# A change to a kernel

A Trainium2 kernel in raw Bass. Each change is traced through the code before it is run; then its result is given, and at the end why.

## The inputs

From the reference program:

~~~python
kernel_name = 'mk_macaron_d2_jaxref_r8_45e3f5'
~~~

The reference program's inputs, by name, type and shape:

~~~text
L0_attn_x: float32 [1, 1024, 256]
L0_attn_Wq: float32 [256, 256]
L0_attn_bq: float32 [256]
L0_attn_Wk: float32 [256, 256]
L0_attn_bk: float32 [256]
L0_attn_Wv: float32 [256, 256]
L0_attn_bv: float32 [256]
L0_attn_Wo: float32 [256, 256]
L0_attn_bo: float32 [256]
L0_ffn_gate_w: float32 [2, 256]
L0_ffn_w_gate: float32 [2, 1024, 256]
L0_ffn_w_up: float32 [2, 1024, 256]
L0_ffn_w_down: float32 [2, 256, 1024]
L1_attn_in_proj_w: float32 [1344, 256]
L1_attn_conv_w: float32 [768, 1, 4]
L1_attn_conv_b: float32 [768]
L1_attn_dt_bias: float32 [64]
L1_attn_A_log: float32 [64]
L1_attn_D: float32 [64]
L1_attn_norm_w: float32 [512]
L1_attn_out_proj_w: float32 [256, 512]
L1_ffn_rw1: float32 [256, 128]
L1_ffn_rw2: float32 [128, 8]
L1_ffn_w1: float32 [8, 256, 1024]
L1_ffn_b1: float32 [8, 1024]
L1_ffn_w2: float32 [8, 1024, 256]
L1_ffn_b2: float32 [8, 256]
~~~

## The kernel

This version passes the check below. Parts that the changes do not touch are left out, as marked.

~~~python
from contextlib import ExitStack
import concourse.bass as bass
from concourse import mybir
F32 = mybir.dt.float32
F16 = mybir.dt.float16
BF16 = mybir.dt.bfloat16
I32 = mybir.dt.int32
U32 = mybir.dt.uint32
ALU = mybir.AluOpType
ACT = mybir.ActivationFunctionType
AX = mybir.AxisListType
P = 128
T = 1024
D = 256
NT = T // P
KD = D // P
FF = 1024
CF = FF // P
E0, E1 = 2, 8
TOP1, TOP2 = 1, 2
NB0 = T * TOP1 // P + E0 - 1
NB1 = T * TOP2 // P + E1 - 1
BANK = 512
# ... lines 24 to 31 left out
        self.sem, self.base = sem, base
# ... lines 33 to 36 left out
        self.eng, self.sem, self.n = eng, sem, 0
# ... lines 38 to 43 left out
        self.tensor, self.size, self.at = tensor, size, 0
    def take(self, shape, dt, parts=P):
        n = 1
        for s in shape:
            n *= s
        width = {F32: 4, I32: 4, U32: 4, F16: 2, BF16: 2}[dt]
        size = (n * width + 31) // 32 * 32
        assert self.at + size <= self.size, ("region is full", self.at + size, self.size)
        ap = self.tensor[0:parts, self.at // 4:(self.at + size) // 4]
        if dt != F32:
            ap = ap.bitcast(dt)
        self.at += size
        ap = ap[:, 0:n]
        if len(shape) > 1:
            names = "abcd"[:len(shape)]
            ap = ap.rearrange(f"p ({' '.join(names)}) -> p {' '.join(names)}", **dict(zip(names, shape)))
        return ap
# ... lines 61 to 71 left out
def layernorm_stage(c, src, XN, stored=None):
    s_st = c.sem("ln_st", NT)
# ... lines 74 to 82 left out
    order, ready, combine = src["order"], src["ready"], src["combine"]
    tok = lambda t: slice(t * P, (t + 1) * P)
    def dve(eng):
        for i in range(NT + 2):
            if i < NT and combine:
                combine[0](eng, i)
            if 1 <= i <= NT:
                t = order[i - 1]
                eng.wait_ge(*s_st(i))
                eng.bn_aggr(mv[:, t, :], stats[:, t, :]).then_inc(s_ag.sem, 1)
            if i < NT:
                t = order[i]
                for part in combine[1:]:
                    part(eng, i)
                eng.wait_ge(*ready(i))
                eng.bn_stats(stats[:, t, :], X[:, t, :]).then_inc(s_st.sem, 1)
            if i >= 2:
                eng.wait_ge(*s_hi(i - 1))
                eng.tensor_tensor(XTl[:, :, tok(order[i - 2])], pst(i - 2), XTh[:, :, tok(order[i - 2])],
                                  ALU.subtract).then_inc(s_lo.sem, 1)
            if 1 <= i <= NT:
                t = order[i - 1]
# ... lines 105 to 107 left out
    def pool(eng):
        for i, t in enumerate(order):
# ... lines 110 to 115 left out
    def act(eng):
        for i in range(NT):
            eng.wait_ge(*s_tps(i + 1))
            eng.activation(XTh[:, :, tok(order[i])], pst(i), ACT.Copy).then_inc(s_hi.sem, 1)
            if stored is not None:
                stored(eng, order[i])
    def pe(eng):
        for i in range(NT):
# ... lines 124 to 126 left out
            for k in range(KD):
                ins = eng.transpose(pst(i)[:, k, :], XN[:, order[i], k * P:(k + 1) * P], c.ident[:, :])
            ins.then_inc(s_tps.sem, 1)
    return dict(dve=dve, act=act, pe=pe, pool=pool, xn=s_xn, hi=s_hi, lo=s_lo)
def split_weights(c, jobs, stage, hi_engine=None, lo_engine=None, after=None):
    chunks = []
    for src, hi, lo in jobs:
        n = src.shape[1]
        w = min(n, stage.shape[2])
        for a in range(0, n, w):
            chunks.append((src, hi, lo, a, min(w, n - a)))
# ... lines 138 to 141 left out
    def sync(eng):
        for i, (src, hi, lo, a, w) in enumerate(chunks):
# ... lines 144 to 148 left out
    def hi_part(eng):
        for i, (src, hi, lo, a, w) in enumerate(chunks):
# ... lines 151 to 159 left out
    def lo_step(eng, i):
        src, hi, lo, a, w = chunks[i]
        eng.wait_ge(*s_hi(i + 1))
        eng.tensor_tensor(lo[:, a:a + w], stage[0:src.shape[0], i % 2, 0:w], hi[:, a:a + w],
# ... lines 164 to 167 left out
    def fetch(eng, i):
        src, hi, lo, a, w = chunks[i]
# ... lines 170 to 175 left out
    def chunk(eng, i):
        eng.wait_ge(*s_in[i % 2](16 * (i // 2 + 1)))
        src, hi, lo, a, w = chunks[i]
# ... lines 179 to 189 left out
def first_weights(c, A, raw, router, router_raw, mats):
# ... lines 191 to 194 left out
    def sync(eng):
        for i, (src, hi, lo) in enumerate(mats):
            for j in range(4):
                at = slice(j * size // 4, (j + 1) * size // 4)
# ... lines 199 to 203 left out
    def act(eng):
        for i, (src, hi, lo) in enumerate(mats):
            eng.wait_ge(*s_in[i](64))
            eng.activation(hi, raw[:, i, :], ACT.Copy).then_inc(s_hi.sem, 1)
    def dve(eng):
        for i, (src, hi, lo) in enumerate(mats):
            eng.wait_ge(*s_hi(i + 2))
            eng.tensor_tensor(lo, raw[:, i, :], hi, ALU.subtract).then_inc(s_lo.sem, 1)
    return dict(sync=sync, router_dve=router_dve, act=act, dve=dve, done=s_lo, count=1 + len(mats))
def moe_stage(c, src, E, TOPK, NB, gated, W, region, meanwhile=None, weights_act=None, weights_dve=None, weights_sync=None):
    XN = region.take([NT, D], F32)
# ... lines 215 to 217 left out
    L = layernorm_stage(c, src, XN, stored)
    order = src["order"]
# ... lines 220 to 223 left out
    ex = region.take([NT, E], F32)
# ... lines 225 to 228 left out
    wk = region.take([TOPK, NT], F32)
# ... lines 230 to 237 left out
    before = region.take([E], F32)
# ... lines 239 to 248 left out
    at = region.at
    h = region.take([2, FF], F32)
    end = region.at
    region.at = at
# ... lines 253 to 255 left out
    region.at = end
# ... lines 257 to 262 left out
    if not gated:
        hid = region.take([T], F32)
# ... lines 265 to 267 left out
        coefT = region.take([T], F32, parts=2 * E)
    n = lambda name, total: c.sem("moe_" + name, total)
    s_hid = n("hid", 0 if gated else T // BANK)
    s_hida = n("hida", 0 if gated else T // BANK)
    s_lg = n("lg", 1)
    s_d = n("d", 1)
    s_ex = n("ex", 1)
# ... lines 275 to 302 left out
    s_xd = c.sem("x_rows", NT)
    s_cf = n("cf", 0 if gated else 1)
    s_cft = n("cft", 0 if gated else 1)
    s_cfc = n("cfc", 0 if gated else T // BANK)
    s_bt = n("bt", 0 if gated else NT)
    s_bts = n("bts", 0 if gated else NT)
    HALVES = T // BANK
    def pe(eng):
        L["pe"](eng)
        for ready in W["router_ready"]:
            eng.wait_ge(*ready)
        if gated:
            for n, t in enumerate(order):
                eng.wait_ge(*L["lo"](n + 1))
                tok = slice(t * P, (t + 1) * P)
                i = 0
                for k in range(KD):
                    for a, b in ((c.XTh, W["gh"]), (c.XTh, W["gl"]), (c.XTl, W["gh"])):
                        ins = eng.matmul(c.bank(5)[:, t * E:(t + 1) * E], a[:, k, tok], b[:, k, :],
# ... lines 322 to 324 left out
        else:
            for s in range(HALVES):
                eng.wait_ge(*L["lo"]((s + 1) * NT // HALVES))
                tok = slice(s * BANK, (s + 1) * BANK)
                i = 0
                for k in range(KD):
                    for a, b in ((W["r1h"], c.XTh), (W["r1l"], c.XTh), (W["r1h"], c.XTl)):
                        ins = eng.matmul(c.bank(s), a[:, k, :], b[:, k, tok], start=(i == 0), stop=(i == 3 * KD - 1))
# ... lines 333 to 343 left out
        for m, todo in enumerate(counts):
            for i, (k, t) in enumerate(todo):
# ... lines 346 to 349 left out
        for t in range(NT):
            out = c.bank(5)[:, NE + t * E:NE + (t + 1) * E]
            todo = [(c.before16, k, t) for k in range(TOPK)] + [(c.ones16, k, u) for u in range(t) for k in range(TOPK)]
            for i, (m, k, u) in enumerate(todo):
# ... lines 354 to 370 left out
        def first(b, p):
# ... lines 372 to 376 left out
            for m, (wh, wl) in enumerate(mats):
                for s in range(FF // BANK):
                    out = c.bank(2 * m + s) if gated else c.bank(2 * p + s)
                    i = 0
                    for k in range(KD):
                        at = bass.ds(e * (KD * FF) + (k * FF + s * BANK), BANK)
# ... lines 383 to 410 left out
        if not gated:
            eng.wait_ge(*s_yi(1))
            for m in range(4):
                ins = eng.matmul(c.bank(m), c.XTh[:, 0, 0:P], c.XTh[:, 0, 0:BANK], start=True, stop=True)
            ins.then_inc(s_pr.sem, 1)
        for ready in W["block_ready"]:
            eng.wait_ge(*ready)
# ... lines 418 to 448 left out
    def act(eng):
        L["act"](eng)
        if not gated:
            W["bias_act"](eng)
            for s in range(HALVES):
                eng.wait_ge(*s_hid(s + 1))
                eng.activation(hid[:, s * BANK:(s + 1) * BANK], c.bank(s), ACT.Gelu).then_inc(s_hida.sem, 1)
        eng.wait_ge(*s_d(1))
        eng.activation(ex[:, :, :], lg[:, :, :], ACT.Exp).then_inc(s_ex.sem, 1)
# ... lines 458 to 498 left out
        if not gated:
            eng.wait_ge(*s_cft(1))
            for s in range(HALVES):
                eng.activation(coefT[:, s * BANK:(s + 1) * BANK], c.bank(2 + s)[0:2 * E, :], ACT.Copy).then_inc(s_cfc.sem, 1)
    def dve(eng):
        L["dve"](eng)
# ... lines 505 to 513 left out
        ins = eng.tensor_tensor(mk[:, 0, :, :], cand[:, :, :], over_e(sm[:, :, 1]), ALU.is_equal)
# ... lines 515 to 524 left out
        eng.wait_ge(*s_ex(1))
        link(eng.tensor_reduce(ssum[:, 0, :], ex[:, :, :], AX.X, ALU.add))
        link(eng.reciprocal(wk[:, 0, :], ssum[:, 0, :]))
# ... lines 528 to 554 left out
        if TOPK == 2:
            link(eng.tensor_scalar(spare[:, :], c.bank(3)[:, 0:NB], T + 0.5, -float(T), ALU.is_gt, ALU.mult))
# ... lines 557 to 564 left out
        if TOPK == 2:
            link(eng.tensor_tensor(tmp[:, :, :], mk[:, 1, :, :], ex[:, :, :], ALU.mult))
            link(eng.tensor_reduce(ssum[:, 1, :], tmp[:, :, :], AX.X, ALU.add))
            link(eng.tensor_tensor(wk[:, 1, :], ssum[:, 1, :], wk[:, 0, :], ALU.mult))
        link(eng.tensor_scalar(wkh[:, :, :], wk[:, :, :], 0.5, None, ALU.mult))
        if not gated:
            eng.tensor_scalar(act_e[:, :, :], c.bank(5)[:, 2 * NE:2 * NE + 2 * E].rearrange("p (k e) -> p k e", e=E), 0.5, None, ALU.is_gt)
            for k in range(TOPK):
                ins = eng.tensor_tensor(t4[:, k, :, :], mk[:, k, :, :], over_e(wk[:, k, :]), ALU.mult)
            link(ins)
            eng.tensor_tensor(coef[:, :, E:2 * E], t4[:, 0, :, :], t4[:, 1, :, :], ALU.add)
            for k in range(TOPK):
                ins = eng.tensor_tensor(t4[:, k, :, :], over_e(wk[:, k, :]), t4[:, k, :, :], ALU.subtract)
# ... lines 578 to 627 left out
    def combine_first(eng, t):
# ... lines 629 to 631 left out
        ins = eng.scalar_tensor_tensor(c.X[:, t, :], yg[t][:, 0, :], wkh[:, 0, t:t + 1], c.X[:, t, :], ALU.mult, ALU.add)
        ins.then_inc(s_xd.sem if TOPK == 1 else s_add.sem, 1)
    def combine_second(eng, t):
        eng.wait_ge(*s_add(t + 1))
        eng.scalar_tensor_tensor(c.X[:, t, :], yg[t][:, 1, :], wkh[:, 1, t:t + 1], c.X[:, t, :], ALU.mult, ALU.add)\
            .then_inc(s_xd.sem, 1)
    def pool(eng):
        L["pool"](eng)
# ... lines 640 to 680 left out
    def sync(eng):
# ... lines 682 to 685 left out
        rows = c.y_dram[1:1 + T * TOPK, :].rearrange("(k t p) d -> t p k d", k=TOPK, t=NT)
        for t in range(NT):
            eng.dma_start(yg[t], rows[t]).then_inc(s_yg[t].sem, 16)
    return dict(pe=pe, act=act, dve=dve, pool=pool, sync=sync, done=s_xd, count=NT, order=list(range(NT)),
                ready=lambda i: s_xd(i + 1), combine=[combine_first, combine_second][:TOPK])
# ... lines 691 to 734 left out
                        col = 2 * (a * E1 + e)
                        ins = eng.matmul(c.bank(6)[:, col:col + 2], w[:, at:at + P], gz[:, e, j, :], start=(i == 0), stop=(i == 2 * CF - 1))
                        i += 1
        ins.then_inc(s_c.sem, 1)
        eng.wait_ge(*s_ct(1))
    def bias_turn(eng):
        for a in range(KD):
            ins = eng.transpose(c.bank(7)[0:E1, a * P:(a + 1) * P], cbT[:, a, :], c.ident[:, :])
        ins.then_inc(s_cr.sem, 1)
    def bias_dve(eng):
        eng.wait_ge(*s_c(1))
        sums = c.bank(6)[:, 0:2 * KD * E1].rearrange("p (a e l) -> p a e l", a=KD, l=2)
        eng.tensor_reduce(cbT[:, :, :], sums, AX.X, ALU.add).then_inc(s_ct.sem, 1)
    def bias_add(eng):
        eng.wait_ge(*s_cr(1))
        eng.tensor_tensor(cb[0:E1, :], c.bank(7)[0:E1, 0:D], b2s, ALU.add).then_inc(s_cb.sem, 1)
    stage_ = dict(sync=sync)
    W = dict(r1h=rr_h, r1l=rr_l, r2=rw2, router_ready=[w1_split["done"](1), s_in(64)], first=[(w1_h, w1_l)], second=(w2_h, w2_l),
             block_ready=[w1_split["done"](w1_split["count"]), s_w2(64)], cb=cb, b1=A["b1row"],
             bias_pe=bias_pe, bias_act=bias_act, bias_dve=bias_dve, bias_pool=bias_pool, bias_turn=bias_turn, bias_add=bias_add, bias_done=s_cb(1))
    return stage_, W
QK_ROWS = 3 * DK
MAX_ROW = QK_ROWS
W2_COLS = E1 * CF * D + KD * (INTER + 2 * STATE + INTER + NH)
CHUNKS = 20
W2_CHUNK = 960
# ... lines 761 to 773 stand in the diff
        mats[m] = tuple(region.take([k * D], F16) for _ in range(2))
        jobs.append((A[m], *mats[m]))
# ... lines 776 to 782 stand in the diff
    XN = region.take([NT, D], F32)
    region.at = at
    w2h = region.take([2, W2_CHUNK], F16)
    w2l = region.take([2, W2_CHUNK], F16)
    qs = region.take([STACKS, T], F16)
    ks = region.take([STACKS, T], F16)
    at = region.at
# ... lines 790 to 796 stand in the diff
    nt = region.take([BANK // 32, 32], F32)
    cx = region.take([BANK], F32)
    end = region.at
    region.at = at
    maskf = region.take([4, P], F32)
    bv = region.take([D], F32)
    region.at = end
    bias = region.take([2, KD], F32)
    bo = region.take([D], F32)
    mask = region.take([4, P], BF16)
    part = region.take([2, HALF, 2], F32)
    mh = region.take([2, 32], F16)
    mt = region.take([2, 32], F16)
    rc = region.take([BANK // 32], F32)
    zero32 = region.take([1], F32)
    L = layernorm_stage(c, src, XN)
    CH = c.XTh[:, :, :].rearrange("p k t -> p (k t)").rearrange("p (g q) -> p g q", q=BANK)
    CL = c.XTl[:, :, :].rearrange("p k t -> p (k t)").rearrange("p (g q) -> p g q", q=BANK)
    s_c = n("c", 16 * 4)
    s_m = n("m", 1)
    s_pj = n("pj", 8)
    s_ph = n("ph", 8)
    s_pl = n("pl", 8)
    s_pd = [n(f"pd{e}", 16 * 6) for e in range(KD)]
    s_v = n("v", NT)
    s_va = n("va", NT)
    s_ld = [n(f"ld{i}", 16 * 4 * ((PAIRS + STACKS - 1 - i) // STACKS)) for i in range(STACKS)]
    s_sm = n("sm", PAIRS * NM)
    s_mx = n("mx", PAIRS * NM)
# ... lines 826 to 835 stand in the diff
    s_cx = n("cx", PAIRS // 2)
    s_ch = n("ch", PAIRS // 2)
    s_cl = n("cl", PAIRS // 2)
    s_wi = [c.sem(f"alone_in{i}", 16 * CHUNKS // 2) for i in range(2)]
    s_wh = c.sem("split_hi", CHUNKS)
    s_wl = c.sem("split_lo", CHUNKS)
    s_ws = [n(f"ws{i}", 16 * 2 * CHUNKS // 2) for i in range(2)]
# ... lines 843 to 849 stand in the diff
        for m, dst in (("wq", qs), ("wk", ks)):
            for j in range(2):
                rows = A[m + "_dram"][:, (2 * p + j) * DK:(2 * p + j + 1) * DK, :]
                eng.dma_start(dst[64 * j:64 * j + QK_ROWS, slot, :], rows).then_inc(s_ld[slot].sem, 16)
    def sync(eng):
        eng.wait_ge(*src["done"](src["count"]))
        eng.dma_start(bias[:, :, :], A["bqk"].rearrange("p (a b) -> p a b", a=2)).then_inc(s_c.sem, 16)
        eng.dma_start(bv[:, :], A["bv"]).then_inc(s_c.sem, 16)
        eng.dma_start(bo[:, :], A["bo"]).then_inc(s_c.sem, 16)
        eng.dma_start(maskf[:, :, :], A["causal"].rearrange("p (a b) -> p a b", a=4)).then_inc(s_c.sem, 16)
        def max_rows(p, s):
# ... lines 861 to 873 stand in the diff
            if e == 0:
                eng.wait_ge(*s_pd[0](16 * 6))
                eng.wait_ge(*s_m(1))
                stacks(eng, 0)
        eng.wait_ge(*s_pd[1](16 * 6))
        for p in range(PAIRS):
# ... lines 880 to 900 stand in the diff
        for t in range(NT):
            if t >= 2:
                eng.wait_ge(*s_va(t - 1))
            i = 0
            for k in range(KD):
                for x, w in ((c.XTh, wh), (c.XTh, wl), (c.XTl, wh)):
                    ins = eng.matmul(c.bank(2 + t % 2)[:, 0:D], x[:, k, t * P:(t + 1) * P], w[:, k, :],
                                     start=(i == 0), stop=(i == 3 * KD - 1))
                    i += 1
            ins.then_inc(s_v.sem, 1)
        eng.wait_ge(*s_m(1))
        eng.wait_ge(*s_va(NT))
        eng.wait_ge(*s_pl(8))
        def maxima(p, n):
            u, b, w = M_PIECES[n]
            i, slot = p * NM + n, p % STACKS
            if n == 0:
                eng.wait_ge(*s_ld[slot](64 * (p // STACKS + 1)))
            if i >= 2:
                eng.wait_ge(*s_mx(i - 1))
            diag = b + w == (u + 1) * P
# ... lines 922 to 928 stand in the diff
                    for j in range(2):
                        rows = slice(64 * j, 64 * j + 64)
# ... lines 931 to 951 stand in the diff
                                     start=True, stop=not diag)
                    if last and not diag:
                        ins.then_inc(s_st.sem, 1)
                if diag:
                    for h in range(2):
                        for j in range(2):
                            rows, n = slice(64 * j, 64 * j + 64), 64 * (h + 1)
                            ins = eng.matmul(outs[j][:, off:off + n], mask[rows, h, :], mask[rows, 3, P - n:P],
                                             start=False, stop=(h == 1))
                            if last and h == 1:
# ... lines 962 to 994 stand in the diff
            i, last = 0, 3 * 4 - 1
            for g in range(4):
                for x, w in ((CH, wh), (CH, wl), (CL, wh)):
                    for s in range(2):
                        rows = slice(64 * s, 64 * s + 64)
                        ins = eng.matmul(c.bank(2 * (t % 2) + s)[:, 0:D], x[rows, g, t * P:(t + 1) * P], w[rows, g, :],
                                         start=(i == 0), stop=(i == last))
                    i += 1
            ins.then_inc(s_o.sem, 1)
            if t + 2 < HALF:
                eng.wait_ge(*s_xd(2 * t + 2))
    def act(eng):
        L["act"](eng)
        eng.wait_ge(*s_c(64))
        for j, (m, e, s) in enumerate(PROJ):
            eng.wait_ge(*s_pj(j + 1))
            b = 0 if m == "wq" else 1
            eng.activation(qk[m][0][:, e, s * BANK:(s + 1) * BANK], c.bank(j % 2), ACT.Identity, bias=bias[:, b, e:e + 1])\
                .then_inc(s_ph.sem, 1)
        eng.wait_ge(*s_pd[0](16 * 6))
# ... lines 1015 to 1028 stand in the diff
        link = c.dve_link
        eng.wait_ge(*s_c(64))
        eng.memset(zero32[:, :], 0.0)
        eng.memset(mh[:, :, :], 0.0)
        eng.tensor_copy(mask[:, 0:2, :], maskf[:, 0:2, :])
        eng.tensor_scalar(mask[:, 2:4, :], maskf[:, 2:4, :], NEG, None, ALU.mult)
        eng.memset(va[:, :, :, DK], 1.0)
        eng.wait_ge(*L["lo"](NT))
        eng.memset(c.bank(7), 0.0)
        for j in range(2):
            ins = eng.memset(ks[64 * j + 32:64 * j + 64, :, :], -1.0)
        ins.then_inc(s_m.sem, 1)
        for j, (m, e, s) in enumerate(PROJ):
            eng.wait_ge(*s_ph(j + 1))
            b = 0 if m == "wq" else 1
            tok = slice(s * BANK, (s + 1) * BANK)
            eng.scalar_tensor_tensor(qk[m][1][:, e, tok], c.bank(j % 2), bias[:, b, e:e + 1], qk[m][0][:, e, tok],
                                     ALU.add, ALU.subtract).then_inc(s_pl.sem, 1)
        for t in range(NT):
            eng.wait_ge(*s_v(t + 1))
            eng.tensor_tensor(va[:, t, :, 0:DK], c.bank(2 + t % 2)[:, 0:D].rearrange("p (h v) -> p h v", v=DK),
                              bv[:, :].rearrange("p (h v) -> p h v", v=DK), ALU.add).then_inc(s_va.sem, 1)
        def turn_maxima(p, s):
            if p:
                eng.wait_ge(*s_ms[s](16 * p))
            eng.transpose(mt[:, s, :], mh[:, s, :]).then_inc(s_mt.sem, 1)
        def maxima(p, n):
# ... lines 1056 to 1064 stand in the diff
            if n == HALF - 1:
                eng.wait_ge(*s_mx(i + 1))
                turn_maxima(p, 0)
            if n == NM - 1:
                eng.wait_ge(*s_mx(i + 1))
                eng.tensor_tensor(mh[:, 1, 0:2 * HALF].rearrange("p (j u) -> p j u", j=2), part[:, :, :, 0], part[:, :, :, 1],
                                  ALU.max).then_inc(s_mh.sem, 1)
                eng.wait_ge(*s_mh(p + 1))
                turn_maxima(p, 1)
        def normalise(p):
            if p:
# ... lines 1076 to 1082 stand in the diff
            eng.wait_ge(*s_rc(p + 1))
# ... lines 1084 to 1089 stand in the diff
                eng.transpose(cx[:, :], nt[:, :, :].rearrange("p b c -> p (b c)")).then_inc(s_cx.sem, 1)
                eng.wait_ge(*s_cx(g + 1))
# ... lines 1092 to 1109 stand in the diff
                eng.wait_ge(*s_xb(NT))
# ... lines 1111 to 1117 stand in the diff
        before_heads(eng)
        eng.wait_ge(*s_c(64))
        eng.wait_ge(*L["xn"](NT))
        for t in range(NT):
            eng.tensor_tensor(c.X[:, t, :], c.X[:, t, :], bo[:, :], ALU.add).then_inc(s_xb.sem, 1)
        eng.wait_ge(*L["lo"](NT))
        eng.wait_ge(*s_m(1))
        eng.wait_ge(*stage_free)
        eng.wait_ge(*s_st(1))
        def w2_in(h, p):
            eng.dma_start(stage[:, p, 0:W2_CHUNK], A["w2"][:, bass.ds(h * W2_CHUNK, W2_CHUNK)]).then_inc(s_wi[p].sem, 16)
        def split_w2(h, p, first_use=False):
            eng.wait_ge(*s_wi[p](16 if first_use else h * 8 + 16 - 8 * p))
            if not first_use:
                eng.wait_ge(*s_ws[p](16 * h - 16 * p))
            eng.tensor_tensor(w2h[:, p, :], stage[:, p, 0:W2_CHUNK], zero32[:, :].to_broadcast([P, W2_CHUNK]), ALU.add).then_inc(s_wh.sem, 1)
            eng.wait_ge(*s_wh(h + 1))
            eng.tensor_tensor(w2l[:, p, :], stage[:, p, 0:W2_CHUNK], w2h[:, p, :], ALU.subtract).then_inc(s_wl.sem, 1)
            eng.wait_ge(*s_wl(h + 1))
        def w2_out(h, p):
            for name, part_ in (("w2h_dram", w2h), ("w2l_dram", w2l)):
                eng.dma_start(A[name][:, bass.ds(h * W2_CHUNK, W2_CHUNK)], part_[:, p, :]).then_inc(s_ws[p].sem, 16)
        w2_in(0, 0)
        w2_in(1, 1)
        for p in range(2):
            split_w2(p, p, True)
            w2_out(p, p)
            w2_in(2 + p, p)
        with eng.Fori(1, CHUNKS // 2 - 1) as i:
            for p in range(2):
                split_w2(2 * i + p, p)
                w2_out(2 * i + p, p)
                w2_in(2 * i + 2 + p, p)
        for p in range(2):
# ... lines 1152 to 1158 stand in the diff
    d = {}
    for m, k in (("wq", "Wq"), ("wk", "Wk"), ("wv", "Wv")):
        d[m] = v["L0_attn_" + k].T.reshape(KD, P, D).transpose(1, 0, 2).reshape(P, -1)
    r = np.arange(64)
    heads = 4 * np.arange(4)[None, :] + 2 * (r % 32 // DK)[:, None] + (r // 32)[:, None]
    rows = v["L0_attn_Wo"].T[heads * DK + (r % DK)[:, None]]
    d["wo"] = np.concatenate([rows, rows]).reshape(P, -1)
    d["bqk"] = np.concatenate([v["L0_attn_" + b].reshape(KD, P).T for b in ("bq", "bk")], 1)
    d["bv"] = np.tile(v["L0_attn_bv"], (P, 1))
    d["bo"] = np.tile(v["L0_attn_bo"], (P, 1))
    j, m = np.arange(P)[:, None] % 64, np.arange(P)[None, :]
    keys = m > j
    early = (m < 64) | (m - 64 < j)
    d["causal"] = np.concatenate([m == j, m == j + 64, keys, early], 1).astype(np.float32)
    return d
def attention_scratch():
    return dict(w2h_dram=(P, CHUNKS * W2_CHUNK, F16), w2l_dram=(P, CHUNKS * W2_CHUNK, F16), wq_dram=(3, H0 * DK, T, F16), wk_dram=(3, H0 * DK, T, F16), max_dram=(PAIRS, 2, P, 32, F16))
NX = (INTER + 2 * STATE) // P
XC = NX * P
DT_MAX = 100.0
LEVELS = 7
PAIRS_T = NT // 2
MIX_W = (KD * XC, KD * INTER, KD * NH)
CHANNELS = (4, 5, 0, 1, 2, 3)
TABLES = [("end", LEVELS), ("all", 0)] + [(m, k) for k in range(LEVELS - 1, -1, -1) for m in ("base", "end")]
TABLE_STEPS = (0, 0, 3, 4, 4, 5)
# ... lines 1185 to 1191 left out
def mixer_stage(c, src, A, region, region2, stage, after):
    n = lambda name, total: c.sem("mix_" + name, total)
    take, take2 = region.take, region2.take
# ... lines 1195 to 1200 left out
    cc = take2([T], F32)
# ... lines 1202 to 1204 left out
    at = region2.at
    v = take2([4, T], F32)
    region2.at = at
    XN = take2([NT, D], F32)
    region2.at = at + 4 * 4 * T
    bb = take2([T], F32)
    wx_h, wx_l = (take2([KD, XC], F16) for _ in range(2))
    wt_h, wt_l = (take2([KD, NH], F16) for _ in range(2))
# ... lines 1213 to 1223 left out
    region2.at = at
    RING = 4
    xw = take2([RING, 2, INTER], F32)
    gm = take2([RING, 2, P], F32)
# ... lines 1228 to 1235 left out
    region2.at = max(end, region2.at)
# ... lines 1237 to 1239 left out
    L = layernorm_stage(c, src, XN)
    UNITS = level_units(3)
    at_unit = {u: i for i, u in enumerate(UNITS)}
# ... lines 1243 to 1290 left out
    s_xd = c.sem("x_rows", NT)
# ... lines 1292 to 1299 left out
    def sync(eng):
# ... lines 1301 to 1304 left out
        for parts, size in (((wt_h, wt_l), MIX_W[2]), ((wx_h, wx_l), MIX_W[0]), ((wg_h, wg_l), MIX_W[1])):
            off = base + {MIX_W[0]: 0, MIX_W[1]: MIX_W[0], MIX_W[2]: MIX_W[0] + MIX_W[1]}[size]
            for dst, name in zip(parts, ("w2h_dram", "w2l_dram")):
                eng.dma_start(dst.rearrange("p k n -> p (k n)"), A[name][:, off:off + size]).then_inc(s_w.sem, 16)
# ... lines 1309 to 1312 left out
    def pe(eng):
        L["pe"](eng)
        xT = (c.XTh, c.XTl)
        eng.wait_ge(*s_w(16 * 6))
        eng.wait_ge(*L["lo"](NT))
# ... lines 1318 to 1326 left out
        for i, ch in enumerate(CHANNELS):
            for _ in range(TABLE_STEPS[i - 1] if i else 0):
# ... lines 1329 to 1332 left out
            for q in range(T // BANK):
                m = 0
                for k in range(KD):
                    for w, x in three((wx_h, wx_l), xT):
                        ins = eng.matmul(c.bank(2 * (i % 3) + q), w[:, k, ch * P:(ch + 1) * P], x[:, k, q * BANK:(q + 1) * BANK],
# ... lines 1338 to 1356 left out
        for t in range(NT):
            tok = slice(t * P, (t + 1) * P)
            ins = eng.matmul(c.bank(t // 4)[:, (t % 4) * P:(t % 4 + 1) * P], bb[:, tok], cc[:, tok], start=True, stop=True)
# ... lines 1360 to 1376 left out
        def unit(i):
# ... lines 1378 to 1382 left out
            for j in range(2):
                ins = eng.matmul(acc(2 * p + j), gm[:, i % RING, j, :], xw[:, i % RING, j, :], start=False, stop=True, skip_group_check=True)
# ... lines 1385 to 1401 left out
        def output(t):
            eng.wait_ge(*s_ye(t + 1))
            eng.wait_ge(*s_wo(1))
            if t:
                eng.wait_ge(*s_xd(t))
# ... lines 1407 to 1412 left out
        for i, (p, k) in enumerate(UNITS):
# ... lines 1414 to 1431 left out
    def act(eng):
        L["act"](eng)
        eng.wait_ge(*s_c(16 * 6))
        eng.activation(vec[:, 1, :], vec[:, 1, :], ACT.Exp).then_inc(s_al.sem, 1)
        eng.wait_ge(*s_dn(1))
        eng.activation(e, e, ACT.Exp).then_inc(s_de.sem, 1)
        eng.wait_ge(*s_de(1))
        eng.activation(e, e, ACT.Ln, bias=1.0).then_inc(s_dl.sem, 1)
# ... lines 1440 to 1446 left out
        def decay(j):
# ... lines 1448 to 1450 left out
            eng.activation(dst, c.bank(6 + j % 2).rearrange("p (t h) -> p t h", h=NH), ACT.Exp).then_inc(s_te.sem, 1)
# ... lines 1452 to 1461 left out
        for i in range(NX):
            for _ in range(TABLE_STEPS[i - 1] if i else 0):
# ... lines 1464 to 1501 left out
    def dve(eng):
        L["dve"](eng)
# ... lines 1504 to 1507 left out
        def convolve(i):
# ... lines 1509 to 1511 left out
            for k in range(CONV_K - 2, -1, -1):
                back = CONV_K - 1 - k
                ins = eng.scalar_tensor_tensor(dest(i)[:, back:T], ps[:, 0:T - back], conv[:, ch, k:k + 1],
                                               dest(i)[:, back:T], ALU.mult, ALU.add)
# ... lines 1516 to 1547 left out
        def decayed(i):
# ... lines 1549 to 1551 left out
            if i >= RING:
                eng.wait_ge(*s_pu(i - RING + 1))
            eng.tensor_tensor(heads(xw[:, i % RING, 0, :]), heads(xt[:, t, :]), spread(wl[:, k, t, :]), ALU.mult).then_inc(s_xa.sem, 1)
# ... lines 1555 to 1575 left out
        def output(t):
            eng.wait_ge(*s_o(t + 1))
            eng.wait_ge(*s_rs(t + 1))
            eng.scalar_tensor_tensor(c.X[:, t, :], c.bank(7)[:, 0:D], ss[:, 1, t:t + 1], c.X[:, t, :], ALU.mult, ALU.add)\
                .then_inc(s_xd.sem, 1)
# ... lines 1581 to 1607 left out
    def pool(eng):
        L["pool"](eng)
# ... lines 1610 to 1612 left out
        for j, (m, k) in enumerate(TABLES):
# ... lines 1614 to 1622 left out
        def decayed(i):
            p, k = UNITS[i]
            t, slot = 2 * p, i % RING
            if i >= RING:
                eng.wait_ge(*s_pu(i - RING + 1))
            eng.tensor_tensor(gm[:, slot, :, :], G[:, t:t + 2, :], gmask[:, k, :].unsqueeze(1).to_broadcast([P, 2, P]), ALU.mult)\
                .then_inc(s_gm.sem, 1)
            eng.wait_ge(*s_tc(10))
            eng.tensor_tensor(heads(xw[:, slot, 1, :]), heads(xt[:, t + 1, :]), spread(wl[:, k, t + 1, :]), ALU.mult).then_inc(s_xb.sem, 1)
# ... lines 1632 to 1656 left out
    return dict(pe=pe, act=act, dve=dve, pool=pool, sync=sync, done=s_xd, count=NT,
                order=list(range(NT)), ready=lambda i: s_xd(i + 1), combine=[])
def mixer_layouts(v):
    import numpy as np
    w = v["L1_attn_in_proj_w"]
    cols = lambda m: m.T.reshape(KD, P, -1).transpose(1, 0, 2).reshape(P, -1)
    j = np.arange(P)
    s, l = j[:, None], j[None, :]
    row = lambda x: np.tile(x.reshape(1, -1), (P, 1))
# ... lines 1666 to 1676 left out
    return dict(
        mix_w=np.concatenate([cols(w[INTER:INTER + XC]), cols(w[:INTER]), cols(w[INTER + XC:])], 1),
        mix_o=v["L1_attn_out_proj_w"].T.reshape(INTER // P, P, D).transpose(1, 0, 2).reshape(P, -1),
        mix_conv=np.concatenate([v["L1_attn_conv_w"].reshape(NX, P, CONV_K), v["L1_attn_conv_b"].reshape(NX, P, 1)], 2)
        .transpose(1, 0, 2).reshape(P, -1),
        mix_vec=np.concatenate([row(v["L1_attn_dt_bias"]), row(v["L1_attn_A_log"]), row(v["L1_attn_D"])], 1),
        mix_norm=v["L1_attn_norm_w"].reshape(INTER // P, P).T,
# ... lines 1684 to 1687 left out
def program(nc, A, out, stages="fafmsm"):
    with ExitStack() as stack:
        c = Ctx(nc, stack)
        psum = stack.enter_context(nc.psum_tensor("psum", [P, 8 * BANK], F32))
        c.bank = lambda i: psum[:, i * BANK:(i + 1) * BANK]
        c.banks = lambda i, n: psum[:, i * BANK:(i + n) * BANK]
        c.X = c.sb("X", [P, NT, D], F32)
        c.XTh = c.sb("XTh", [P, KD, T], F16)
        c.XTl = c.sb("XTl", [P, KD, T], F16)
# ... lines 1697 to 1700 left out
        iota = c.sb("iota", [P, sum(widths)], F32)
        cols = [iota[:, sum(widths[:i]):sum(widths[:i + 1])] for i in range(len(widths))]
# ... lines 1703 to 1727 left out
        gate_h, gate_l, up_h, up_l, down_h, down_l = (r0.take([E0 * KD * FF], F16) for _ in range(6))
        rg_h, rg_l = (smallr.take([KD, E0], F16) for _ in range(2))
        r1 = Region(mem1, 4 * E1 * KD * FF)
        w1_h, w1_l = (r1.take([E1 * KD * FF], F16) for _ in range(2))
        r2 = Region(mem2, 4 * E1 * CF * D)
        w2_h, w2_l = (r2.take([E1 * CF * D], F16) for _ in range(2))
        rr_h, rr_l = (smallr.take([KD, P], F16) for _ in range(2))
# ... lines 1735 to 1738 left out
        mats_r.at = mats_r.size - (3 * KD + 4) * D * 4
# ... lines 1740 to 1750 left out
        st = dict(order=list(range(NT)), ready=lambda i: s_x[i](16), combine=[])
# ... lines 1752 to 1761 left out
        for n, kind in enumerate(stages):
            if kind == "f":
                st = moe_stage(c, st, E0, TOP1, NB0, True, W0, Region(mem2, mats_at), w1_during if n == 0 else None,
# ... lines 1765 to 1767 left out
            elif kind == "m":
                if not l1_ready:
# ... lines 1770 to 1773 left out
                    weights, W1 = l1_weights(c, A, stage, split1, w2_stored, w1_h, w1_l, w2_h, w2_l, rr_h, rr_l, rw2, cb, keep,
                                             [st["done"](st["count"]), split1["done"](split1["count"])])
# ... lines 1776 to 1779 left out
                st = moe_stage(c, st, E1, TOP2, NB1, False, W1, reg)
                W1 = dict(W1, bias_pe=lambda e: None, bias_act=lambda e: None, bias_dve=lambda e: None, bias_pool=lambda e: None,
                          bias_turn=lambda e: None, bias_add=lambda e: None)
            elif kind == "a":
                st = attention_stage(c, st, A, Region(mem2, mats_at), mats, split0["done"](split0["count"]),
                                     stage, split1["done"](split1["count"]),
                                     w1_rest)
                w2_stored = st["w2_stored"]
            elif kind == "s":
                reg = Region(mem0, size0)
                reg.at = mixer_at
                st = mixer_stage(c, st, A, reg, Region(mem2, 4 * E1 * CF * D), stage, [split1["done"](split1["count"])])
            progs.append(st)
            if kind == "s" and l1_ready:
                s_back = c.sem("w2_back", 32)
                def back(eng, mixed=st["done"](st["count"])):
# ... lines 1796 to 1800 left out
        with nc.Block() as block:
            @block.sync
            def _(eng):
# ... lines 1804 to 1806 left out
                eng.dma_start(stage[:, 0, 0:P], A["before"]).then_inc(s_const.sem, 16)
# ... lines 1808 to 1814 left out
                for t in range(NT):
                    eng.wait_ge(*st["ready"](t))
# ... lines 1817 to 1819 left out
            def _(eng):
# ... lines 1821 to 1824 left out
            def _(eng):
# ... lines 1826 to 1837 left out
                for t in range(NT):
                    for part in st["combine"]:
                        part(eng, t)
            @block.tensor
            def _(eng):
# ... lines 1843 to 1848 left out
            def _(eng):
# ... lines 1850 to 1853 left out
def layouts(v):
# ... lines 1855 to 1860 left out
    d = dict(
        x=v["L0_attn_x"].reshape(T, D),
# ... lines 1863 to 1873 left out
        before=(j[:, None] < j[None, :]).astype(np.float32),
        iota=np.concatenate([np.tile(io, (P, 1)), 1 + np.arange(TOP2 * NT)[None, :] * P + j[:, None], (j % E1)[:, None],
                             1 + TOP2 * T + j[:, None]], 1).astype(np.float32),
# ... lines 1877 to 1882 left out
def build(nc, arrays, stages="fafmsm"):
    A = {k: nc.dram_tensor(f"in_{k}", a.shape, mybir.dt.from_np(a.dtype), kind="ExternalInput").ap() for k, a in arrays.items()}
    scratch = dict(xn_dram=(T + 1, D, F32), y_dram=(TOP2 * T + 1 + NB1 * P, D, F32), **attention_scratch())
    for k, (*shape, dt) in scratch.items():
        A[k] = nc.dram_tensor(k, tuple(shape), dt, kind="Internal").ap()
    out = nc.dram_tensor("out_x", (T, D), F32, kind="ExternalOutput").ap()
    program(nc, A, out, stages)
def kernel(**inputs):
# ... lines 1891 to 1896 left out
    return r.results[0]["out_x"].reshape(1, T, D)
~~~

## The check

Each version is built for the chip and then run in the instruction-level simulator with its race detector on. The run must end, and the outputs must be finite and agree with the reference within bounds. A version can fail by a data race, a semaphore race, a deadlock, NaN or inf, wrong values, a read of memory that it has not written, or a refusal by the build. The simulator fills memory that was never written with NaN and refuses most reads of bytes that still belong to an earlier tile.

## Change 1, to the kernel above

~~~diff
--- before.py
+++ after.py
@@ -761,13 +761,25 @@
 PAIRS = H0 // 2
 HALF = NT // 2
 M_PIECES = [(u, b, min(BANK, (u + 1) * P - b)) for u in range(NT) for b in range(0, (u + 1) * P, BANK)]
-S_PIECES = [((0, 0),), ((1, 0), (3, 0)), ((2, 0),),
-            ((0, 1),), ((1, 1),), ((2, 1),), ((3, 1),), ((4, 1),), ((5, 1), (7, 1)), ((6, 1),)]
-NM, NS = len(M_PIECES), len(S_PIECES)
-M_STEPS = (2, 2, 1, 1, 1, 1, 1, 1, 1, 1)
-def query_span(k, s):
-    a = max(k * P, s * BANK)
-    return a, (s + 1) * BANK - a
+GROUPS = ((0, 3, 4, 7), (1, 2, 5, 6))
+PLACE = {t: 4 * y + i for y, tiles in enumerate(GROUPS) for i, t in enumerate(tiles)}
+MAX_AT = {t: 2 * y + i % 2 for y, tiles in enumerate(GROUPS) for i, t in enumerate(tiles)}
+S_KEYS = (((0,), (1, 7), (2, 6), (3, 5), (4,)), ((0,), (1,), (2, 6), (3, 4), (5,)))
+NM, NS = len(M_PIECES), len(S_KEYS[0])
+M_STEPS = (3, 2, 3, 2, 2)
+M_LEAD = 7
+def query_span(k, y):
+    n = sum(t >= k for t in GROUPS[y])
+    return (4 * y + 4 - n) * P, n * P
+def unit_width(y, i):
+    return sum(query_span(k, y)[1] for k in S_KEYS[y][i])
+def maxima_at(g):
+    out, at = [], 0
+    p, i = divmod(g + M_LEAD, NS)
+    if 0 <= p < PAIRS:
+        at = sum(M_STEPS[:i])
+        out = [(p, n) for n in range(at, at + M_STEPS[i])]
+    return out
 def attention_weights(c, A, region):
     mats, jobs = {}, []
     for m, k in (("wq", KD), ("wk", KD), ("wv", KD), ("wo", 4)):
@@ -776,7 +788,7 @@
     return {m: tuple(x.rearrange("p (k e) -> p k e", e=D) for x in v) for m, v in mats.items()}, jobs
 def attention_stage(c, src, A, region, mats, mats_ready, stage, stage_free, before_heads):
     n = lambda name, total: c.sem("att_" + name, total)
-    STACKS, RING, LAG = 3, 4, 2
+    STACKS, RING = 3, 2
     VW = DK + 1
     va = region.take([NT, H0, VW], F32)
     at = region.at
@@ -790,7 +802,7 @@
     qk = {m: tuple(region.take([KD, T], F16) for _ in range(2)) for m in ("wq", "wk")}
     end = region.at
     region.at = at
-    pt = region.take([RING, 2, BANK], F32)
+    pt = region.take([RING, 4, BANK], F32)
     region.at = max(end, region.at)
     at = region.at
     tn = region.take([BANK // 32, 32], F32)
@@ -826,10 +838,10 @@
     s_mh = n("mh", PAIRS)
     s_mt = n("mt", PAIRS * 2)
     s_ms = [n(f"ms{i}", 16 * PAIRS) for i in range(2)]
-    s_mr = [n(f"mr{i}", 32 * PAIRS) for i in range(2)]
-    s_st = n("st", PAIRS * NS * 2)
-    s_ex = n("ex", PAIRS * NS * 2)
-    s_pv = n("pv", PAIRS * NS)
+    s_mr = [n(f"mr{i}", 64 * PAIRS) for i in range(2)]
+    s_st = n("st", PAIRS * NS * 4)
+    s_ex = n("ex", PAIRS * NS * 4)
+    s_pv = n("pv", PAIRS * NS * 4)
     s_tn = n("tn", PAIRS)
     s_rc = n("rc", PAIRS)
     s_nt = n("nt", PAIRS)
@@ -843,7 +855,7 @@
     s_xb = n("xb", NT)
     s_o = c.sem("projected", HALF)
     s_xd = c.sem("x_rows", NT)
-    PROJ = [(m, e, s) for e in range(KD) for m in ("wq", "wk") for s in range(T // BANK)]
+    PROJ = [(m, e, s) for e in range(KD) for m in ("wk", "wq") for s in range(T // BANK)]
     ORDER = {"wq": (0, 0, 1), "wk": (0, 1, 0)}
     def stacks(eng, p):
         slot = p % STACKS
@@ -861,13 +873,14 @@
             eng.wait_ge(*s_mt(2 * p + s + 1))
             eng.dma_start(A["max_dram"][p, s], mt[:, s, :]).then_inc(s_ms[s].sem, 16)
             eng.wait_ge(*s_ms[s](16 * (p + 1)))
-            rows = A["max_dram"][p, s].rearrange("(b j u) r -> j u b r", b=4, u=HALF)
+            rows = A["max_dram"][p, s].rearrange("(b j y t) r -> j y t b r", b=4, y=2, t=2)
             for j in range(2):
-                row = qs[64 * j + MAX_ROW:64 * j + MAX_ROW + 1, p % STACKS, s * BANK:(s + 1) * BANK]
-                eng.dma_start(row.rearrange("o (u b r) -> o u b r", u=HALF, b=4), rows[j:j + 1, 0:HALF])\
-                    .then_inc(s_mr[s].sem, 16)
+                row = qs[64 * j + MAX_ROW:64 * j + MAX_ROW + 1, p % STACKS, :]
+                row = row.rearrange("o (y g t b r) -> o y g t b r", y=2, g=2, t=2, b=4)
+                for y in range(2):
+                    eng.dma_start(row[:, y, s], rows[j:j + 1, y]).then_inc(s_mr[s].sem, 16)
         for e in range(KD):
-            for j, m in enumerate(("wq", "wk")):
+            for j, m in enumerate(("wk", "wq")):
                 eng.wait_ge(*s_pl(4 * e + 2 * j + 2))
                 for g, part_ in enumerate(ORDER[m]):
                     eng.dma_start(A[m + "_dram"][g, e * P:(e + 1) * P, :], qk[m][part_][:, e, :]).then_inc(s_pd[e].sem, 16)
@@ -880,21 +893,25 @@
             for s in range(2):
                 max_rows(p, s)
             if p and p + STACKS - 1 < PAIRS:
-                eng.wait_ge(*s_st(2 * NS * p))
+                eng.wait_ge(*s_st(4 * NS * p))
                 stacks(eng, p + STACKS - 1)
+    def tokens(m, x, k, s):
+        if m == "wk":
+            return x[:, k, s * BANK:(s + 1) * BANK]
+        tiles = x[:, k, :].rearrange("p (a c r) -> p a c r", a=2, c=4)
+        return tiles[:, :, 1:3, :] if s else tiles[:, :, 0:4:3, :]
     def pe(eng):
         L["pe"](eng)
         eng.wait_ge(*mats_ready)
         for j, (m, e, s) in enumerate(PROJ):
-            tok = slice(s * BANK, (s + 1) * BANK)
-            eng.wait_ge(*L["lo"]((s + 1) * NT // 2))
+            eng.wait_ge(*L["lo"]((s + 1) * NT // 2 if m == "wk" else NT))
             if j >= 2:
                 eng.wait_ge(*s_pl(j - 1))
             wh, wl = mats[m]
             i = 0
             for k in range(KD):
                 for w, x in ((wh, c.XTh), (wl, c.XTh), (wh, c.XTl)):
-                    ins = eng.matmul(c.bank(j % 2), w[:, k, e * P:(e + 1) * P], x[:, k, tok], start=(i == 0), stop=(i == 3 * KD - 1))
+                    ins = eng.matmul(c.bank(j % 2), w[:, k, e * P:(e + 1) * P], tokens(m, x, k, s), start=(i == 0), stop=(i == 3 * KD - 1))
                     i += 1
             ins.then_inc(s_pj.sem, 1)
         wh, wl = mats["wv"]
@@ -922,7 +939,7 @@
             outs = [c.bank(2 * (i % 2) + j) for j in range(2)]
             for j in range(2):
                 rows = slice(64 * j, 64 * j + QK_ROWS)
-                ins = eng.matmul(outs[j][:, 0:w], qs[rows, slot, u * P:(u + 1) * P], ks[rows, slot, b:b + w],
+                ins = eng.matmul(outs[j][:, 0:w], qs[rows, slot, PLACE[u] * P:(PLACE[u] + 1) * P], ks[rows, slot, b:b + w],
                                  start=True, stop=not diag)
             if diag:
                 for h in range(2):
@@ -931,21 +948,20 @@
                         ins = eng.matmul(outs[j][:, w - P + 64 * h:w], mask[rows, h, :], mask[rows, 2, 0:P - 64 * h],
                                          start=False, stop=(h == 1))
             ins.then_inc(s_sm.sem, 1)
-        def scores(p, i):
-            slot, at = p % STACKS, (p * NS + i) * 2
-            if i == 0:
-                eng.wait_ge(*s_mr[0](32 * (p + 1)))
-            if i == 3:
-                eng.wait_ge(*s_mr[1](32 * (p + 1)))
+        def scores(p, i, y):
+            slot, at = p % STACKS, (p * NS + i) * 4 + 2 * y
+            if i == 0 and y == 0:
+                for s in range(2):
+                    eng.wait_ge(*s_mr[s](64 * (p + 1)))
             if at >= 3:
                 eng.wait_ge(*s_ex(at - 2))
             if at + 1 >= 3:
                 eng.wait_ge(*s_ex(at - 1))
             outs = [c.bank(4 + (at + j) % 3) for j in range(2)]
             off = 0
-            for k, s in S_PIECES[i]:
-                a, w = query_span(k, s)
-                diag, last = a == k * P, (k, s) == S_PIECES[i][-1]
+            for k in S_KEYS[y][i]:
+                a, w = query_span(k, y)
+                diag, last = k in GROUPS[y], k == S_KEYS[y][i][-1]
                 for j in range(2):
                     rows = slice(64 * j, 64 * j + MAX_ROW + 1)
                     ins = eng.matmul(outs[j][:, off:off + w], ks[rows, slot, k * P:(k + 1) * P], qs[rows, slot, a:a + w],
@@ -962,33 +978,39 @@
                                 ins.then_inc(s_st.sem, 1)
                 off += w
         def product(p, i):
-            eng.wait_ge(*s_ex((p * NS + i + 1) * 2))
+            g = p * NS + i
+            eng.wait_ge(*s_ex(4 * (g + 1)))
             if i == 0 and p:
                 eng.wait_ge(*s_tn(p))
-            off = 0
-            for k, s in S_PIECES[i]:
-                a, w = query_span(k, s)
-                last = k == S_PIECES[2 if s == 0 else NS - 1][-1][0]
-                for j in range(2):
-                    out = c.bank(7)[32 * (2 * s + j):32 * (2 * s + j) + VW, a - s * BANK:a - s * BANK + w]
-                    ins = eng.matmul(out, va[:, k, 2 * p + j, :], pt[:, (p * NS + i) % RING, j, off:off + w],
-                                     start=(k == 0), stop=last)
-                off += w
-            ins.then_inc(s_pv.sem, 1)
-        for n in range(NM):
-            maxima(0, n)
-        for p in range(PAIRS):
-            m = 0
-            for i in range(NS):
-                scores(p, i)
-                if p + 1 < PAIRS:
-                    for _ in range(M_STEPS[i]):
-                        maxima(p + 1, m)
-                        m += 1
-                if p * NS + i >= LAG:
-                    product(*divmod(p * NS + i - LAG, NS))
-        for i in range(PAIRS * NS - LAG, PAIRS * NS):
-            product(*divmod(i, NS))
+            off = [0, 0]
+            for n in range(2):
+                for y in range(2):
+                    if n >= len(S_KEYS[y][i]):
+                        continue
+                    k = S_KEYS[y][i][n]
+                    a, w = query_span(k, y)
+                    for j in range(2):
+                        at = 32 * (2 * y + j)
+                        ins = eng.matmul(c.bank(7)[at:at + VW, a - y * BANK:a - y * BANK + w], va[:, k, 2 * p + j, :],
+                                         pt[:, g % RING, 2 * y + j, off[y]:off[y] + w], start=(k == 0), stop=(k == S_KEYS[y][-1][-1]))
+                        if n == len(S_KEYS[y][i]) - 1:
+                            ins.then_inc(s_pv.sem, 1)
+                    off[y] += w
+        for g in range(-M_LEAD, 0):
+            for p, n in maxima_at(g):
+                maxima(p, n)
+        for g in range(PAIRS * NS):
+            p, i = divmod(g, NS)
+            pieces = maxima_at(g)
+            scores(p, i, 0)
+            for q, n in pieces[:1]:
+                maxima(q, n)
+            scores(p, i, 1)
+            for q, n in pieces[1:]:
+                maxima(q, n)
+            if g:
+                product(*divmod(g - 1, NS))
+        product(PAIRS - 1, NS - 1)
         wh, wl = mats["wo"]
         eng.wait_ge(*s_cl(PAIRS // 2))
         for t in range(HALF):
@@ -1015,14 +1037,15 @@
         eng.wait_ge(*s_m(1))
         for p in range(1, STACKS):
             stacks(eng, p)
-        for p in range(PAIRS):
-            for i in range(NS):
-                at, w = (p * NS + i) * 2, sum(query_span(k, s)[1] for k, s in S_PIECES[i])
-                if p * NS + i >= RING:
-                    eng.wait_ge(*s_pv(p * NS + i - RING + 1))
+        for g in range(PAIRS * NS):
+            if g >= RING:
+                eng.wait_ge(*s_pv(4 * (g - RING + 1)))
+            for y in range(2):
+                w = unit_width(y, g % NS)
                 for j in range(2):
-                    eng.wait_ge(*s_st(at + j + 1))
-                    eng.activation(pt[:, (p * NS + i) % RING, j, 0:w], c.bank(4 + (at + j) % 3)[:, 0:w], ACT.Exp,
+                    at = 4 * g + 2 * y + j
+                    eng.wait_ge(*s_st(at + 1))
+                    eng.activation(pt[:, g % RING, 2 * y + j, 0:w], c.bank(4 + at % 3)[:, 0:w], ACT.Exp,
                                    scale=DK ** -0.5).then_inc(s_ex.sem, 1)
     def dve(eng):
         L["dve"](eng)
@@ -1056,9 +1079,9 @@
             u, b, w = M_PIECES[n]
             i = p * NM + n
             if u < HALF:
-                out = mh[:, 0, 0:2 * HALF].rearrange("p (j u) -> p j u", j=2)[:, :, u]
+                out = mh[:, 0, 0:2 * HALF].rearrange("p (j u) -> p j u", j=2)[:, :, MAX_AT[u]]
             else:
-                out = part[:, :, u - HALF, 0 if b == 0 else 1]
+                out = part[:, :, MAX_AT[u], 0 if b == 0 else 1]
             eng.wait_ge(*s_sm(i + 1))
             eng.tensor_reduce(out, c.banks(2 * (i % 2), 2).rearrange("p (j q) -> p j q", j=2)[:, :, 0:w], AX.X, ALU.max)\
                 .then_inc(s_mx.sem, 1)
@@ -1076,7 +1099,7 @@
                 eng.wait_ge(*s_nt(p))
             if p > 1 and p % 2 == 0:
                 eng.wait_ge(*s_cl(p // 2))
-            eng.wait_ge(*s_pv(NS * (p + 1)))
+            eng.wait_ge(*s_pv(4 * NS * (p + 1)))
             eng.transpose(tn[:, :, :].rearrange("p b c -> p (b c)"), c.bank(7)).then_inc(s_tn.sem, 1)
             eng.wait_ge(*s_tn(p + 1))
             eng.reciprocal(rc[:, :], tn[:, :, DK]).then_inc(s_rc.sem, 1)
@@ -1084,6 +1107,7 @@
             half = slice(DK * (p % 2), DK * (p % 2 + 1))
             eng.tensor_tensor(nt[:, :, half], tn[:, :, 0:DK], rc[:, :].unsqueeze(2).to_broadcast([P, BANK // 32, DK]), ALU.mult)\
                 .then_inc(s_nt.sem, 1)
+        def turn_back(p):
             if p % 2:
                 g = p // 2
                 eng.wait_ge(*s_nt(p + 1))
@@ -1092,18 +1116,22 @@
                 eng.tensor_copy(CH[:, g, :], cx[:, :]).then_inc(s_ch.sem, 1)
                 eng.wait_ge(*s_ch(g + 1))
                 eng.tensor_tensor(CL[:, g, :], cx[:, :], CH[:, g, :], ALU.subtract).then_inc(s_cl.sem, 1)
-        for n in range(NM):
-            maxima(0, n)
-        for p in range(PAIRS):
-            if p + 1 < PAIRS:
-                for n in range(HALF + 1):
-                    maxima(p + 1, n)
-            if p:
+        for g in range(-M_LEAD, 0):
+            for q, n in maxima_at(g):
+                maxima(q, n)
+        for g in range(PAIRS * NS):
+            p, i = divmod(g, NS)
+            if p and i == 1:
                 normalise(p - 1)
-            if p + 1 < PAIRS:
-                for n in range(HALF + 1, NM):
-                    maxima(p + 1, n)
+            pieces = maxima_at(g)
+            for q, n in pieces[:2]:
+                maxima(q, n)
+            if p and i == 2:
+                turn_back(p - 1)
+            for q, n in pieces[2:]:
+                maxima(q, n)
         normalise(PAIRS - 1)
+        turn_back(PAIRS - 1)
         for t in range(HALF):
             eng.wait_ge(*s_o(t + 1))
             if t == 0:
@@ -1111,7 +1139,7 @@
                 for p in range(2):
                     eng.wait_ge(*s_ws[p](16 * CHUNKS))
             for s in range(2):
-                u = t + HALF * s
+                u = GROUPS[s][t]
                 eng.tensor_tensor(c.X[:, u, :], c.bank(2 * (t % 2) + s)[:, 0:D], c.X[:, u, :], ALU.add).then_inc(s_xd.sem, 1)
     def pool(eng):
         L["pool"](eng)
@@ -1152,7 +1180,7 @@
             split_w2(CHUNKS - 2 + p, p)
             w2_out(CHUNKS - 2 + p, p)
     return dict(pe=pe, act=act, dve=dve, pool=pool, sync=sync, done=s_xd, count=NT,
-                order=[t + HALF * h for t in range(HALF) for h in range(2)], ready=lambda i: s_xd(i + 1), combine=[],
+                order=[GROUPS[s][t] for t in range(HALF) for s in range(2)], ready=lambda i: s_xd(i + 1), combine=[],
                 w2_stored=[s_ws[p](16 * CHUNKS) for p in range(2)])
 def attention_layouts(v):
     import numpy as np
~~~

### Trace

1. The hunks, in order.
- Constants: `S_PIECES` gives way to `GROUPS`, `PLACE`, `MAX_AT`, `S_KEYS`; `M_STEPS` becomes (3,2,3,2,2), `M_LEAD = 7`, and `maxima_at` is added.
- `RING` goes 4 to 2; `pt` becomes [2, 4, BANK].
- Semaphore totals: `s_mr` 64 per pair, `s_st`/`s_ex`/`s_pv` PAIRS*NS*4.
- `PROJ` and the sync loop take wk before wq.
- `max_rows` writes permuted query positions with four DMAs.
- sync waits `s_st(4*NS*p)`.
- PE gains `tokens`, `PLACE`, new `scores`, `product` and main loop.
- act loops over g.
- DVE gets new maxima columns, `turn_back` split off, and a new schedule.
- Output tile u and `order` follow `GROUPS`.

2. Constants. `M_PIECES` has one piece for u=0..3 and two for u=4..7, so NM=12, and 3+2+3+2+2=12. `PLACE` is 0:0, 3:1, 4:2, 7:3, 1:4, 2:5, 5:6, 6:7. `MAX_AT` gives {0:0, 3:1, 1:2, 2:3} below 4 and {4:0, 7:1, 5:2, 6:3} above, so no column is written twice.

3. Keys and widths. For y=0, the units are 512, 384+128, 384+128, 384+128, 256. For y=1, they are 512, 512, 384+128, 256+256, 256. All fit BANK. Key 7 has no queries in group 1, and it is absent there. `diag = k in GROUPS[y]` needs tile k first in the span: k=3, y=0 has n=3, so a=128, and PLACE[3]=1. Agreed.

4. `pt` bytes: 4*2*512 before and 2*4*512 now, so the same size.

5. Projection. Is the wq slice right? `rearrange("p (a c r)", a=2, c=4)` with c = 0:4:3 picks tiles 0, 3, 4, 7, and 1:3 picks 1, 2, 5, 6, each 512 columns. Dim 0 is still the partitions and later dims step along the row, as the SBUF page asks. PE waits `L["lo"](NT)` for wq, which covers every tile. The bias index goes by m, and the stores wait `s_pl(4*e + 2*j + 2)`, where j=0 is wk in both lists. That closes.

6. Maximum rows. `mt` row 32b + 4j + 2y + t holds tile column 2y+t. The destination `(y g t b r)` has r=32, and `row[:, y, s]` matches i = 2g+t with g = s, because places 0,1 of a group hold tiles below 4. Shapes [1,2,4,32] agree on both sides. Four DMAs of 16 give 64.

7. Scores. Banks are 4+(at+j)%3; the previous user is at+j-3, and `s_ex(at - 2)` and `s_ex(at - 1)` cover both outputs. Each key's diagonal accumulation follows its own start matmul before the next key's start, so the zero-region clear hurts nothing.

8. Product. Bank 7 uses quadrant 2y+j; key 0 starts over 512 columns and the last keys 4 and 5 stop. Four increments per unit; the PE finishes matmuls in order. act waits `s_pv(4*(g-1))` before reusing slot g%2, which is product(g-2). PE issues product(g-2) in iteration g-1, ahead of scores(g, 1). No cycle appears there.

9. DVE schedule. normalise(p-1) at g=5p+1 waits `s_pv(20p)`, from product(5p-1), issued by PE in iteration 5p. PE's product(5p) in iteration 5p+1 waits `s_tn(p)`. The maxima between them wait only on `s_mx` from DVE, which follows normalise. turn_back precedes the next normalise, which keeps its `s_nt` and `s_cl` waits. No cycle.

10. Stacks. maxima(p+2, 0) is at g=5p+3 and waits `s_ld`; stacks(p+2) waits `s_st(20p)`, done by g=5p-1. max_rows(p, 1) needs maxima(p, 11) at g=5p-3. Progress holds. The slot's maximum row is rewritten only after that load, hence after the old scores.

11. `s_mr` with the new lead. Can increments of two pairs be outstanding on one semaphore at a wait? Prologue g=-7..-1 gives g+7=0..6: all twelve pieces of pair 0, then (1,0)..(1,4). Piece (1,3) has n == HALF-1, so DVE runs turn_maxima(1, 0) in the prologue, after only `s_ms[0](16)`. That raises `s_mt` to 3.

12. On sync: max_rows(0,0) issues four DMAs on `s_mr[0]`; max_rows(0,1) waits `s_mt(2)` and `s_ms[1](16)`. For p=0 the `if p and ...` branch is skipped. max_rows(1,0) then waits `s_mt(3)` and `s_ms[0](32)` and issues four more DMAs on `s_mr[0]`. No line on this path waits on `s_mr[0]` or anything after it. The only waiter is PE in scores(0,0,0): `eng.wait_ge(*s_mr[s](64 * (p + 1)))`, that is 64, and it comes after PE issued (1,3).

13. So up to 128 counts can be in flight against a wait for 64. Does queue order close it? The Trainium skill's "DMA: Bandwidth & Descriptors" says completion is not FIFO per issuing engine, and that two in-flight DMAs sharing a semaphore can satisfy a wait before the first has landed. The `s_ms[1]` wait in between is on another semaphore and counts nothing on `s_mr[0]`. Pair 1's increments can therefore stand in for pair 0's.

14. Before the change, (p+1, 0) was issued after scores(p, 0), which had already waited `s_mr[0]`; that order is gone. Middle trip p=3: piece (4,3) is at g=14, and scores(3,0) waits at g=15, so the overlap repeats. For sync, `s_st(20p)` proves only pair p-1 done. `s_mr[1]` is safe: (p+1, 11) is at g=5p+2, after the wait at g=5p.

15. The tail: `u = GROUPS[s][t]` matches CH columns t*P of half s, and `order` lists the same sequence as the `s_xd` increments. Later stages use `order`; the omitted lines there are not judged.

16. Weighing. Geometry, banks and progress hold. The fault is the wait on `s_mr[0]`, which different pairs' DMA increments can meet; it is structural for every pair but the last. The values would probably still be right in practice, so the race detector is where it would be met. The remaining doubt is whether the detector treats one queue's DMAs as ordered. The forecast is a semaphore race.

Verdict before the run: it fails with a semaphore race (chance of passing: 27 in 100).

### Result

The version failed with a semaphore race.

~~~text
SemaphoreRace: SP (I-141) increments semaphore 188:att_mr0 from 64 to 80 and is not ordered after PE (I-5795)'s wait for it >= 64, which can be met by SP (I-127) (incremented it to 16), SP (I-128) (incremented it to 32), SP (I-129) (incremented it to 48), SP (I-130) (incremented it to 64) and also by SP (I-128) (incremented it to 32), SP (I-129) (incremented it to 48), SP (I-130) (incremented it to 64) and this update: on hardware the wait may pass after either.
~~~

## Trying a fix

Steps 11 to 13 found this fault. I-127 to I-130 are pair 0's four DMAs on `s_mr[0]`, reaching 64; I-141 is pair 1's first, from 64 to 80; I-5795 is the PE wait in `scores(0, 0, 0)`. Pair 1's DMAs must follow the landing of pair 0's four.

~~~diff
--- before.py
+++ after.py
@@ -875,4 +875,6 @@
             eng.wait_ge(*s_ms[s](16 * (p + 1)))
             rows = A["max_dram"][p, s].rearrange("(b j y t) r -> j y t b r", b=4, y=2, t=2)
+            if p:
+                eng.wait_ge(*s_mr[s](64 * p))
             for j in range(2):
                 row = qs[64 * j + MAX_ROW:64 * j + MAX_ROW + 1, p % STACKS, :]
~~~

Before pair p adds to `s_mr[s]`, sync has seen all 64 * p earlier counts, so no later DMA can replace one that the PE counts, for either s. The awaited DMAs are already issued and need nothing from the PE, so no cycle arises. No semaphore, total or byte changes. The remaining risk is a second fault, hidden so far, in the reordered keys, the ring of two or an omitted consumer of `order`; the recounted waits make that look modest. Chance of passing: 84 in 100.

The patched version passed the check.

The pass confirms that holding SP until the earlier counts of `s_mr[s]` have landed ends the race; the patched version was not run on a chip. It cures the fault. On `s_mr[1]` the added wait is already met when SP reaches it: by the order in step 14, SP's `s_mt` wait there follows PE's wait on the previous pair's count. "must follow the landing" is too strong: following PE's wait would also do.

## Why change 1 failed

An increment that a wait did not count, but that is large enough to stand in for one that it counted, is safe only if it is ordered after that wait or after the increments counted. The Trainium skill's DMA page gives the ground: DMAs sharing a semaphore finish independently. Before the change, `maxima(p + 1, m)` came after `scores(p, i)`, so the wait had passed.

The trace in hindsight. The forecast was right, and steps 11 to 14 decided it. Recounted: g = -7 to -1 gives units 0 to 6, hence twelve pieces plus five; (4,3) falls at g=14 against the wait at g=15; (p+1, 11) at g=5p+2 follows the wait at g=5p. These hold.

Step 9's "which follows normalise" is wrong in detail: PE's maxima in iteration 5p+1 wait for `s_mx` of the pieces of g=5p, which DVE runs before normalise; its closure stands.

Step 16's "The values would probably still be right in practice" is a guess that no run tests. Its doubt is settled for this wait: the detector does not take the increments of these DMAs on `s_mr[0]` as ordered by their queue. The patched version shows that the geometry, bank and progress closures of steps 2 to 10 hid no failure that the check meets.

To carry over. When a software-pipelining lead moves a producer's trigger ahead of the consumer's wait, recheck for each DMA semaphore whether the next trip's increments can start before this trip's wait passes and before this trip's DMAs have landed; if so, the shared count no longer names which DMA landed.
